# A change to a kernel

A Trainium2 kernel in Tile for eight cores. Each change is traced through the code before it is run; then its result is given, and at the end why.

## The inputs

From the reference program:

~~~python
kernel_name = 'mk_seq_postln_d1_jaxref_r8_9094c1'
~~~

The reference program's inputs, by name, type and shape, before any split over the cores:

~~~text
L0_attn_x: bfloat16 [2, 512, 512]
L0_attn_in_proj_w: bfloat16 [18560, 512]
L0_attn_conv_w: bfloat16 [10240, 1, 4]
L0_attn_conv_b: bfloat16 [10240]
L0_attn_dt_bias: bfloat16 [128]
L0_attn_A_log: bfloat16 [128]
L0_attn_D: bfloat16 [128]
L0_attn_norm_w: bfloat16 [8192]
L0_attn_out_proj_w: bfloat16 [512, 8192]
L0_ffn_lora_A: bfloat16 [8, 16, 512]
L0_ffn_lora_B: bfloat16 [8, 512, 16]
L0_ffn_W: bfloat16 [512, 512]
L0_ffn_bias: bfloat16 [512]
L0_ffn_lora_weights: bfloat16 [8]
~~~

## The kernel

This version passes the check below.

~~~python
import numpy as np
import concourse.bass as bass
import concourse.tile as tile
from concourse import mybir
BF = mybir.dt.bfloat16
F32 = mybir.dt.float32
ALU = mybir.AluOpType
ACT = mybir.ActivationFunctionType
GROUPS = [list(range(8))]
SH = ("core_a", "core_b", "hbm")
NH = 16
CH = 1024
NE = 8
K1 = 7
K2 = 14
NP = 14
def input_shard_spec():
    return {
        "L0_attn_dt_bias": (SH,),
        "L0_attn_A_log": (SH,),
        "L0_attn_D": (SH,),
        "L0_attn_norm_w": (SH,),
        "L0_attn_out_proj_w": (None, SH),
    }
def _consts():
    k = np.arange(128)
    tri = (k[:, None] <= k[None, :]).astype(np.float32)
    ident = np.eye(128, dtype=np.float32)
    t = (k % 32) // 4
    j = k % 4
    isl = t < 3
    iss = (t >= 3) & (t < 6)
    isn = t >= 6
    m = np.zeros((128, 16), np.float32)
    m[:, 0] = -np.isin(t, [1, 2, 4, 5]).astype(np.float32)
    m[:, 1] = -np.isin(t, [2, 5]).astype(np.float32)
    for jj in range(4):
        m[:, 2 + jj] = isl * (j == jj)
        m[:, 6 + jj] = (~isl) * (j == jj)
    m[:, 10] = -1.0 * iss + 1.0 * isn
    m[:, 11] = 1.0 * isl
    i32 = np.zeros((128, 32), np.float32)
    i32[k, k % 32] = 1.0
    kk = k % 32
    sp = np.arange(32)
    ml = np.where(((kk[:, None] < 31) & (kk[:, None] < sp[None, :])) | (kk[:, None] == 31), -1e30, 0.0).astype(np.float32)
    mr = np.zeros((128, 224), np.float32)
    mr[:, 0:96] = (kk == 31)[:, None]
    mr[:, 96:128] = (kk[:, None] == sp[None, :]) & (kk < 31)[:, None]
    sel = np.zeros((128, 64), np.float32)
    sel[k, k % 16] = 1.0
    sel[k, 48 + k % 16] = 1.0
    f = np.concatenate([tri, ident, m], axis=1)
    b = np.concatenate([ident, i32, ml, mr, sel], axis=1).astype(mybir.dt.np(BF))
    return f, b
def kernel(tc, ins, outs):
    nc = tc.nc
    out = outs[0]
    x = ins["L0_attn_x"]
    w_in = ins["L0_attn_in_proj_w"]
    conv_w = ins["L0_attn_conv_w"]
    conv_b = ins["L0_attn_conv_b"]
    cf, cb = _consts()
    cdram = nc.inline_tensor(cf, name="ssd_consts")
    bdram = nc.inline_tensor(cb, name="ssd_consts_b")
    from contextlib import ExitStack
    with ExitStack() as es:
        cp = es.enter_context(tc.sbuf_pool(name="persist", bufs=1))
        wk = es.enter_context(tc.sbuf_pool(name="work", bufs=2))
        ps = es.enter_context(tc.psum_pool(name="ps", bufs=8))
        dr = es.enter_context(tc.tile_pool(name="dram", bufs=1, space=bass.MemoryType.DRAM))
        def bank(dt=F32, cols=512, p=128):
            return ps.tile([p, cols], dt, name="bk", tag="bk")
        def k1(shape, dt, name):
            return wk.tile(shape, dt, name=name, tag="k1", bufs=K1)
        def k2(shape, dt, name):
            return wk.tile(shape, dt, name=name, tag="k2", bufs=K2)
        es.enter_context(
            tc.manual_schedule(
                engines={mybir.EngineType.PE, mybir.EngineType.Activation, mybir.EngineType.DVE, mybir.EngineType.Pool}
            )
        )
        xT = cp.tile([128, 4, 1024], BF, name="xT")
        xf = x[:, :, :].flatten_outer_dims()
        def tload(o, i, eng=None):
            (eng or nc.sync).dma_start_transpose(out=o, in_=i)
        cst = cp.tile([128, 272], F32, name="cst")
        cstb = cp.tile([128, 480], BF, name="cstb")
        nc.scalar.preload_act_table_set("natural_log_exp_and_others")
        nc.gpsimd.dma_start(out=cstb[:], in_=bdram[:, :])
        tload(xT[:, :, 0:512], xf[0:512, :])
        pid = nc.partition_id()
        wdtT = cp.tile([128, 4, 16], BF, name="wdtT")
        whP = cp.tile([128, 4, 2, 4, 4, 32], BF, name="whP")
        wgT = cp.tile([128, 4, 1024], BF, name="wgT")
        wbT = cp.tile([128, 4, 128], BF, name="wbT")
        wcT = cp.tile([128, 4, 128], BF, name="wcT")
        wfT = cp.tile([128, 4, 512], BF, name="wfT")
        whN = cp.tile([128, 8, 512], BF, name="whN", tag="wT")
        for c in range(2):
            nc.scalar.dma_start(
                out=whN[:, 2 * c:2 * c + 2, :], in_=w_in[bass.ds(pid * 1024 + (8192 + 256 * c), 256), :].rearrange("(b p) c -> p b c", p=128)
            )
        tload(wdtT[:], w_in[bass.ds(pid * 16 + 18432, 16), :])
        tload(xT[:, :, 512:1024], xf[512:1024, :])
        tload(whN[:, 4:8, :], w_in[bass.ds(pid * 1024 + (8192 + 512), 512), :])
        tload(wbT[:], w_in[bass.ds(pid * 128 + 16384, 128), :])
        tload(wcT[:, :, 0:96], w_in[bass.ds(pid * 128 + (17408 + 32), 96), :])
        tload(wcT[:, :, 96:128], w_in[bass.ds(pid * 128 + 17408, 32), :])
        for c in range(4):
            tload(wgT[:, :, 256 * c:256 * c + 256], w_in[bass.ds(pid * 1024 + (256 * c), 256), :])
        tri = cst[:, 0:128]
        ident = cst[:, 128:256]
        msk = cst[:, 256:272]
        identb = cstb[:, 0:128]
        i32b = cstb[:, 128:160]
        mskb = cstb[:, 160:416]
        sels = [cstb[:, 416:448], cstb[:, 448:480]]
        def whperm(g, dve=(0, 2)):
            if g == 1:
                for kt in range(4):
                    src = whN[:, 4 + kt, :].rearrange("p (i j r) -> p j i r", i=4, j=4)
                    nc.gpsimd.tensor_copy(whP[:, kt, g], src)
                return
            pts = [bank(BF, 512) for _ in range(4)]
            for hf in range(2):
                for kt in range(4):
                    for i in (2 * hf, 2 * hf + 1):
                        nc.tensor.transpose(pts[kt][:, 128 * i:128 * i + 128], whN[:, 4 * g + i, 128 * kt:128 * kt + 128], identb)
            for kt in range(4):
                src = pts[kt][:].rearrange("p (i j r) -> p j i r", i=4, j=4)
                if kt not in dve:
                    nc.scalar.copy(whP[:, kt, g], src)
                else:
                    nc.vector.tensor_copy(whP[:, kt, g], src)
        hb = cp.tile([128, 32], BF, name="hb")
        nc.gpsimd.dma_start(out=hb[:, 0:16], in_=ins["L0_attn_dt_bias"][:].partition_broadcast(128))
        nc.gpsimd.dma_start(out=hb[:, 16:32], in_=ins["L0_attn_A_log"][:].partition_broadcast(128))
        nc.gpsimd.dma_start(out=cst[:], in_=cdram[:, :])
        sm = cp.tile([128, 66], BF, name="sm")
        CB, DD, NW, WP, CBB, WB = 0, 8, 16, 24, 56, 58
        for i in range(4):
            for g in range(2):
                nc.gpsimd.dma_start(
                    out=sm[32 * i:32 * i + 32, WP + 16 * g:WP + 16 * g + 16].rearrange("r (j k) -> r j k", k=4),
                    in_=conv_w[bass.ds(pid * 1024 + (512 * g + 128 * i), 128), 0, :].rearrange("(j r) k -> r j k", r=32),
                )
        for q, base in enumerate((8192, 9216)):
            nc.gpsimd.dma_start(out=sm[:, CBB + q:CBB + q + 1], in_=conv_b[bass.ds(pid * 128 + base, 128)].unsqueeze(1), allow_slow_non_contiguous=True)
            sp = 32 * q
            nc.gpsimd.dma_start(out=sm[0:128 - sp, WB + 4 * q:WB + 4 * q + 4], in_=conv_w[bass.ds(pid * 128 + (base + sp), 128 - sp), 0, :])
            if sp:
                nc.gpsimd.dma_start(out=sm[128 - sp:128, WB + 4 * q:WB + 4 * q + 4], in_=conv_w[bass.ds(pid * 128 + base, sp), 0, :])
        nc.gpsimd.dma_start(out=sm[:, CB:CB + 8], in_=conv_b[bass.ds(pid * 1024, 1024)].rearrange("(b p) -> p b", p=128), allow_slow_non_contiguous=True)
        for h in range(2):
            nc.gpsimd.dma_start(
                out=sm[64 * h:64 * h + 64, DD:DD + 8],
                in_=ins["L0_attn_D"][:].rearrange("(b t) -> t b", t=2)[h, :].partition_broadcast(64),
                allow_slow_non_contiguous=True,
            )
        nc.gpsimd.dma_start(out=sm[:, NW:NW + 8], in_=ins["L0_attn_norm_w"][:].rearrange("(b p) -> p b", p=128), allow_slow_non_contiguous=True)
        idb = cp.tile([97, 96], BF, name="idb")
        preR = cp.tile([128, NP, 516], BF, name="preR")
        onesb = cp.tile([128, 128], BF, name="onesb")
        nc.vector.memset(onesb[:], 1.0)
        nc.vector.memset(preR[:, :, 0:4], 0.0)
        def warm(n):
            pw_ = bank()
            for _ in range(n):
                nc.tensor.matmul(pw_[:].rearrange("p (a l) -> p a l", l=128), onesb[:], onesb[:].unsqueeze(1).to_broadcast([128, 4, 128]), start=True, stop=True)
        warm(9)
        epsT = cp.tile([128, 1], F32, name="epsT")
        nc.vector.memset(epsT[:], 1e-5)
        onesf = cp.tile([128, 128], F32, name="onesf")
        nc.vector.memset(onesf[:], 1.0)
        strict = cp.tile([128, 128], F32, name="strict")
        expA = cp.tile([128, 16], F32, name="expA")
        nc.scalar.activation(expA[:], hb[:, 16:32], ACT.Exp)
        smf = cp.tile([128, 66], F32, name="smf")
        dgw = cp.tile([128, 32, 32], BF, name="dgw")
        dgb = cp.tile([128, 8, 32], BF, name="dgb")
        def conv_consts():
            nc.gpsimd.tensor_copy(smf[:], sm[:])
            nc.gpsimd.tensor_tensor(
                out=dgw[:],
                in0=i32b.unsqueeze(1).to_broadcast([128, 32, 32]),
                in1=sm[:, WP:WP + 32].unsqueeze(2).to_broadcast([128, 32, 32]),
                op=ALU.mult,
            )
            nc.gpsimd.tensor_tensor(
                out=dgb[:],
                in0=i32b.unsqueeze(1).to_broadcast([128, 8, 32]),
                in1=sm[:, WB:WB + 8].unsqueeze(2).to_broadcast([128, 8, 32]),
                op=ALU.mult,
            )
        xcm = cp.tile([128, 8, 1024], BF, name="xcm")
        xtm = cp.tile([128, 2, 4, 1024], BF, name="xtm")
        sg = cp.tile([128, 8, 1024], BF, name="sg")
        bcm = cp.tile([128, 1024], BF, name="bcm")
        ccm = cp.tile([128, 1024], BF, name="ccm")
        btm = cp.tile([128, 2, 4, 128], BF, name="btm")
        dram_eA = [dr.tile([4, 16, 128], BF, name=f"eAd{b}") for b in range(2)]
        st = {}
        reps = []
        for b in range(2):
            arep = k2([128, 16, 8, 4], F32, "arep")
            lrep = k1([128, 16, 8, 4], BF, "lrep")
            nc.vector.memset(arep[:, :, 6:8, :], 0.0)
            nc.vector.memset(lrep[:, :, 0:6, :], 0.0)
            reps.append((arep, lrep))
        def dt_a(b):
            s = st[b] = dict(E={})
            pd = bank()
            for z in range(4):
                for kt in range(4):
                    nc.tensor.matmul(
                        pd[:, 16 * z:16 * z + 16], xT[:, kt, 512 * b + 128 * z:512 * b + 128 * z + 128], wdtT[:, kt, :], start=kt == 0, stop=kt == 3
                    )
            r = wk.tile([128, 4, 16], F32, name="r", bufs=1)
            nc.vector.tensor_tensor(
                out=r[:], in0=pd[:, 0:64].rearrange("p (z h) -> p z h", h=16), in1=hb[:, 0:16].unsqueeze(1).to_broadcast([128, 4, 16]), op=ALU.add
            )
            na = wk.tile([128, 4, 16], F32, name="na", bufs=1)
            nc.vector.scalar_tensor_tensor(out=na[:], in0=r[:], scalar=-1.0, in1=r[:], op0=ALU.mult, op1=ALU.min)
            nc.scalar.activation(na[:], na[:], ACT.Exp)
            nc.scalar.activation(na[:], na[:], ACT.Ln, bias=1.0)
            dt = cp.tile([128, 4, 16], F32, name=f"dt{b}")
            nc.vector.scalar_tensor_tensor(out=dt[:], in0=r[:], scalar=0.0, in1=na[:], op0=ALU.max, op1=ALU.add)
            nc.vector.tensor_scalar(out=dt[:], in0=dt[:], scalar1=100.0, scalar2=0.0, op0=ALU.min, op1=ALU.max)
            s["dt"] = dt
        def dt_a2(b):
            s = st[b]
            dt = s["dt"]
            arep, lrep = reps[b]
            ln = wk.tile([128, 4, 16], F32, name="ln", bufs=1)
            nc.vector.tensor_scalar(out=ln[:], in0=dt[:], scalar1=1e-18, scalar2=None, op0=ALU.max)
            nc.scalar.activation(ln[:], ln[:], ACT.Ln)
            dtA = wk.tile([128, 4, 16], F32, name="dtA", bufs=2)
            nc.vector.scalar_tensor_tensor(
                out=dtA[:], in0=dt[:], scalar=-1.0, in1=expA[:].unsqueeze(1).to_broadcast([128, 4, 16]), op0=ALU.mult, op1=ALU.mult
            )
            nc.vector.tensor_copy(arep[:, :, 0:6, :], dtA[:].rearrange("p z (q j) -> p (z q) j", j=4).unsqueeze(2).to_broadcast([128, 16, 6, 4]))
            lnv = ln[:].rearrange("p z (q j) -> p (z q) j", j=4)
            nc.vector.tensor_copy(lrep[:, :, 6, :], lnv)
            nc.vector.tensor_tensor(out=lrep[:, :, 7, :], in0=lnv, in1=lrep[:, :, 6, :], op=ALU.subtract)
            s.update(dtA=dtA, arep=arep, lrep=lrep)
        def dt_b1(b):
            s = st[b]
            pv = bank()
            af = s["arep"][:].rearrange("p a t j -> p (a t j)")
            lf = s["lrep"][:].rearrange("p a t j -> p (a t j)")
            for z in range(4):
                nc.tensor.matmul(pv[:, 128 * z:128 * z + 128], af[:, 128 * z:128 * z + 128], tri, start=True, stop=False)
                nc.tensor.matmul(pv[:, 128 * z:128 * z + 128], lf[:, 128 * z:128 * z + 128], identb, start=False, stop=True)
            hi = k1([128, 512], BF, "hi")
            nc.scalar.copy(hi[:], pv[:])
            s.update(hi=hi, pv=pv)
            pw = bank()
            dtAf = s["dtA"][:].rearrange("p z h -> p (z h)")
            nc.tensor.matmul(pw[:, 0:64], strict[:], dtAf, start=True, stop=True)
            nc.tensor.matmul(pw[:, 64:128], onesf[:], dtAf, start=True, stop=True)
            s["pw"] = pw
        def dt_b1c(b):
            s = st[b]
            pv, pw, hi = s["pv"], s["pw"], s["hi"]
            s["r1"] = r1 = k2([128, 512], F32, "r1")
            nc.vector.scalar_tensor_tensor(out=r1[:], in0=hi[:], scalar=msk[:, 0:1], in1=pv[:], op0=ALU.mult, op1=ALU.add)
            ear = k1([128, 512], BF, "ear")
            nc.scalar.activation(ear[:], pv[:], ACT.Exp)
            for q in range(4):
                nc.sync.dma_start(
                    out=dram_eA[b][:, 4 * q:4 * q + 4, :].rearrange("z h l -> h z l"), in_=ear[32 * q:32 * q + 4, :].rearrange("h (z l) -> h z l", l=128)
                )
            ew = wk.tile([128, 128], F32, name="ew", bufs=2)
            nc.scalar.activation(ew[:], pw[:, 0:128], ACT.Exp)
            s.update(ew=ew)
        def dt_b2(b):
            s = st[b]
            ew = s["ew"]
            r1 = s["r1"]
            mid = k1([128, 512], BF, "mid")
            nc.vector.tensor_copy(mid[:], r1[:])
            val = k1([128, 512], BF, "val")
            nc.vector.scalar_tensor_tensor(out=val[:], in0=mid[:], scalar=msk[:, 1:2], in1=r1[:], op0=ALU.mult, op1=ALU.add)
            s1 = k1([128, 512], BF, "s1")
            nc.vector.tensor_scalar(out=s1[:], in0=val[:], scalar1=msk[:, 10:11], scalar2=msk[:, 11:12], op0=ALU.mult, op1=ALU.add)
            mv = wk.tile([128, 4, 4, 128], BF, name=f"mv{b}", tag="eab")
            for jj in range(4):
                nc.vector.tensor_scalar(
                    out=mv[:, :, jj, :], in0=val[:].rearrange("p (z l) -> p z l", l=128),
                    scalar1=msk[:, 2 + jj:3 + jj], scalar2=msk[:, 6 + jj:7 + jj], op0=ALU.mult, op1=ALU.add,
                )
            w = cp.tile([128, 4, 16], BF, name=f"w{b}")
            nc.vector.tensor_tensor(out=w[:], in0=ew[:, 0:64].rearrange("p (z h) -> p z h", h=16), in1=s["dt"][:], op=ALU.mult)
            dcy = cp.tile([128, 4, 16], F32, name=f"dcy{b}")
            nc.vector.tensor_copy(dcy[:], ew[:, 64:128].rearrange("p (z h) -> p z h", h=16))
            s.update(w=w, dcy=dcy, mv=mv, s1=s1)
        def decay(b, z):
            s = st[b]
            e = wk.tile([128, 16, 128], BF, name="e", bufs=NE)
            bks = [bank() for _ in range(4)]
            for i in range(4):
                for q in range(4):
                    nc.tensor.matmul(
                        bks[q][32 * i:32 * i + 32, :].rearrange("p (h l) -> p h l", l=128),
                        mskb[32 * q:32 * q + 32, 0:32],
                        mskb[32 * q:32 * q + 32, 128 - 32 * i:256 - 32 * i].unsqueeze(1).to_broadcast([32, 4, 128]),
                        start=True, stop=False, tile_position=(32 * q, 32 * i), skip_group_check=True,
                    )
            for q in range(4):
                rr = slice(32 * q, 32 * q + 32)
                nc.tensor.matmul(bks[q][:], s["s1"][rr, 128 * z:128 * z + 128], s["mv"][rr, z].rearrange("p j l -> p (j l)"), start=False, stop=True, tile_position=(32 * q, 0), skip_group_check=True)
            for q in range(4):
                nc.scalar.activation(e[:, 4 * q:4 * q + 4, :], bks[q][:].rearrange("p (h l) -> p h l", l=128), ACT.Exp)
            s["E"][z] = e
        slots = list(range(NP))
        pres = {}
        def proj(key, lhs, b, act=False):
            p_ = bank()
            for kt in range(4):
                nc.tensor.matmul(p_[:], lhs(kt), xT[:, kt, 512 * b:512 * b + 512], start=kt == 0, stop=kt == 3)
            k = slots.pop(0)
            if act == "later":
                pres[key] = k
                return lambda: nc.scalar.copy(preR[:, k, 4:516], p_[:])
            if act:
                nc.scalar.copy(preR[:, k, 4:516], p_[:])
            else:
                nc.vector.tensor_copy(preR[:, k, 4:516], p_[:])
            pres[key] = k
        def proj_x(b, g, j, act=False):
            return proj((b, g, j), lambda kt: whP[:, kt, g, j].rearrange("p i r -> p (i r)"), b, act)
        def proj_bc(b, q):
            proj((b, "bc", q), lambda kt: (wbT, wcT)[q][:, kt, :], b)
        def conv_x(b, g):
            bs = 512 * b
            os_ = [bank() for _ in range(4)]
            for k in range(4):
                for i in range(4):
                    for j in range(4):
                        nc.tensor.matmul(
                            os_[i][32 * j:32 * j + 32, :],
                            dgw[32 * i:32 * i + 32, 16 * g + 4 * j + k, :],
                            preR[32 * i:32 * i + 32, pres[(b, g, j)], 1 + k:513 + k],
                            start=k == 0, stop=k == 3, tile_position=(32 * i, 32 * j),
                        )
            slots.extend(pres[(b, g, j)] for j in range(4))
            for i in range(4):
                blk = 4 * g + i
                nc.scalar.activation(xcm[:, blk, bs:bs + 512], os_[i][:], ACT.Silu, bias=smf[:, CB + blk:CB + blk + 1])
                nc.sync.dma_start_transpose(out=xtm[:, b, :, 128 * blk:128 * blk + 128], in_=xcm[:, blk, bs:bs + 512])
        def scale_D(b):
            for blk in range(8):
                sl = xcm[:, blk, 512 * b:512 * b + 512]
                nc.vector.tensor_scalar(out=sl, in0=sl, scalar1=smf[:, DD + blk:DD + blk + 1], scalar2=None, op0=ALU.mult)
        def conv_bc(b):
            bs = 512 * b
            os_ = [bank(), bank()]
            for k in range(4):
                for i in range(4):
                    for q in range(2):
                        j = (i + q) % 4
                        nc.tensor.matmul(
                            os_[q][32 * j:32 * j + 32, :],
                            dgb[32 * i:32 * i + 32, 4 * q + k, :],
                            preR[32 * i:32 * i + 32, pres[(b, "bc", q)], 1 + k:513 + k],
                            start=k == 0, stop=k == 3, tile_position=(32 * i, 32 * j),
                        )
            slots.extend(pres[(b, "bc", q)] for q in range(2))
            for q, dst in enumerate((bcm, ccm)):
                nc.scalar.activation(dst[:, bs:bs + 512], os_[q][:], ACT.Silu, bias=smf[:, CBB + q:CBB + q + 1])
            nc.sync.dma_start_transpose(out=btm[:, b], in_=bcm[:, bs:bs + 512])
        def gate(b, blks):
            bs = 512 * b
            for blk in blks:
                p_ = bank()
                for kt in range(4):
                    nc.tensor.matmul(p_[:], wgT[:, kt, 128 * blk:128 * blk + 128], xT[:, kt, bs:bs + 512], start=kt == 0, stop=kt == 3)
                nc.scalar.activation(sg[:, blk, bs:bs + 512], p_[:], ACT.Silu)
        recvA = cp.tile([96, 512], BF, name="recvA")
        recvB = [cp.tile([128, 512], BF, name=f"recvB{j}") for j in range(2)]
        def rslot(b, z):
            c = 4 * b + z
            return recvA[16 * c:16 * c + 16, :]
        T = {}
        def bz(c):
            return c // 4, c % 4
        def S_(c):
            b, z = bz(c)
            c0 = 512 * b + 128 * z
            pS = bank()
            nc.tensor.matmul(pS[:, 0:128], bcm[:, c0:c0 + 128], ccm[:, c0:c0 + 128], start=True, stop=True)
            S = wk.tile([128, 128], BF, name="S", bufs=4)
            nc.scalar.copy(S[:], pS[:, 0:128])
            T["S", c] = S
        def M_(c):
            if c > 7:
                return
            b, z = bz(c)
            e = st[b]["E"][z]
            nc.vector.tensor_tensor(out=e[:], in0=e[:], in1=T["S", c][:].unsqueeze(1).to_broadcast([128, 16, 128]), op=ALU.mult)
        def C_(c):
            b, z = bz(c)
            if z == 0:
                return
            c0 = 512 * b + 128 * z
            eab = wk.tile([128, 16, 128], BF, name="eab", tag="eab")
            nc.sync.dma_start(out=eab[:].rearrange("p h l -> p (h l)"), in_=dram_eA[b][z].rearrange("h l -> (h l)").partition_broadcast(128))
            nc.vector.tensor_tensor(out=eab[:], in0=eab[:], in1=ccm[:, c0:c0 + 128].unsqueeze(1).to_broadcast([128, 16, 128]), op=ALU.mult)
            T["C", c] = eab
        def xs_(c):
            b, z = bz(c)
            if z == 3 or c > 7:
                return
            xs = k2([128, 16, 64], BF, "xs")
            nc.gpsimd.tensor_tensor(
                out=xs[:], in0=xtm[:, b, z, :].rearrange("p (h c) -> p h c", c=64), in1=st[b]["w"][:, z, :].unsqueeze(2).to_broadcast([128, 16, 64]), op=ALU.mult
            )
            T["xs", c] = xs
        def tmp_(c):
            b, z = bz(c)
            if z == 0 or z == 3:
                return
            tmp = k2([128, 16, 64], BF, "ptmp")
            nc.gpsimd.tensor_tensor(
                out=tmp[:], in0=T["prev", c][:].rearrange("p (h c) -> p h c", c=64), in1=st[b]["dcy"][:, z, :].unsqueeze(2).to_broadcast([128, 16, 64]), op=ALU.mult
            )
            T["tmp", c] = tmp
        def st_(c, dve=False):
            b, z = bz(c)
            if z == 3 or c > 7:
                return
            nprev = k2([128, 1024], BF, "prev")
            for hf in range(2):
                pst = bank()
                nc.tensor.matmul(pst[:], btm[:, b, z, :], T["xs", c][:, 8 * hf:8 * hf + 8, :].rearrange("p h c -> p (h c)"), start=True, stop=True)
                if dve:
                    nc.vector.tensor_copy(nprev[:, 512 * hf:512 * hf + 512], pst[:])
                else:
                    nc.scalar.copy(nprev[:, 512 * hf:512 * hf + 512], pst[:])
            T["prev", c + 1] = nprev
        def pa_(c):
            b, z = bz(c)
            if z == 3 or z == 0 or c > 7:
                return
            p = T["prev", c + 1]
            for hf in range(2):
                o_ = p[:, 512 * hf:512 * hf + 512]
                nc.vector.tensor_tensor(out=o_, in0=o_, in1=T["tmp", c][:, 8 * hf:8 * hf + 8, :].rearrange("p h c -> p (h c)"), op=ALU.add)
        def Y_(c):
            b, z = bz(c)
            M = st[b]["E"][z]
            y = [k1([128, 4, 128], BF, "y") for _ in range(2)]
            for hf in range(2):
                pY = bank()
                for pr in range(4):
                    blk = 4 * hf + pr
                    for t in range(2):
                        h = 2 * blk + t
                        nc.tensor.matmul(
                            pY[64 * t:64 * t + 64, 128 * pr:128 * pr + 128], xtm[:, b, z, 64 * h:64 * h + 64], M[:, h, :],
                            start=True, stop=z == 0, tile_position=(0, 64 * t),
                        )
                    if z > 0:
                        for t in range(2):
                            h = 2 * blk + t
                            nc.tensor.matmul(
                                pY[64 * t:64 * t + 64, 128 * pr:128 * pr + 128], T["prev", c][:, 64 * h:64 * h + 64], T["C", c][:, h, :],
                                start=False, stop=True, tile_position=(0, 64 * t),
                            )
                nc.scalar.copy(y[hf][:], pY[:].rearrange("p (a l) -> p a l", l=128))
            T["y", c] = y
        def g_(c):
            b, z = bz(c)
            c0 = 512 * b + 128 * z
            y = T["y", c]
            g = k2([128, 8, 128], BF, "g")
            for hf in range(2):
                nc.vector.tensor_tensor(out=y[hf][:], in0=y[hf][:], in1=xcm[:, 4 * hf:4 * hf + 4, c0:c0 + 128], op=ALU.add)
            for hf in range(2):
                nc.vector.tensor_tensor(out=g[:, 4 * hf:4 * hf + 4, :], in0=y[hf][:], in1=sg[:, 4 * hf:4 * hf + 4, c0:c0 + 128], op=ALU.mult)
            T["g", c] = g
        def sq_(c, dve=False):
            g2 = k2([128, 8, 128], BF, "g2")
            if dve:
                nc.vector.tensor_tensor(out=g2[:], in0=T["g", c][:], in1=T["g", c][:], op=ALU.mult)
            else:
                nc.scalar.activation(g2[:], T["g", c][:], ACT.Square)
            T["g2", c] = g2
        rsT = cp.tile([128, 8], F32, name="rsT")
        def pq_(c):
            pq = bank()
            for blk in range(8):
                nc.tensor.matmul(pq[:, 0:1], T["g2", c][:, blk, :], onesb[:, 0:1], start=blk == 0, stop=blk == 7)
            if c < 3:
                nc.vector.tensor_scalar(out=rsT[:, c:c + 1], in0=pq[:, 0:1], scalar1=1.0 / 1024.0, scalar2=1e-5, op0=ALU.mult, op1=ALU.add)
            T["pq", c] = pq
        def rs_(c, n=1):
            if c < 3:
                nc.scalar.activation(rsT[:, c:c + n], rsT[:, c:c + n], ACT.Ln)
            else:
                nc.scalar.activation(rsT[:, c:c + 1], T["pq", c][:, 0:1], ACT.Ln, scale=1.0 / 1024.0, bias=epsT[:])
            nc.scalar.activation(rsT[:, c:c + n], rsT[:, c:c + n], ACT.Exp, scale=-0.5)
        def po_(c, blks=range(8)):
            if blks[0] == 0:
                T["po", c] = bank()
            po = T["po", c]
            for blk in blks:
                nc.tensor.matmul(po[:], T["g", c][:, blk, :], woT[:, blk, :], start=blk == 0, stop=blk == 7)
        def pt_(c, dve=False):
            part = wk.tile([128, 512], BF, name="part", bufs=6)
            st[c // 4]["part", c % 4] = part
            if dve:
                nc.vector.tensor_scalar(out=part[:], in0=T["po", c][:], scalar1=rsT[:, c:c + 1], scalar2=None, op0=ALU.mult)
                return
            nc.scalar.activation(part[:], T["po", c][:], ACT.Copy, scale=rsT[:, c:c + 1])
        def reduce(*bz, stream=None):
            ros = [rslot(*k) for k in bz]
            parts = [st[b]["part", z] for b, z in bz]
            with tc.collective(replica_groups=GROUPS, shared_outs=ros, shared_ins=[p[:] for p in parts], sems=1, **(dict(stream=stream) if stream else {})) as cc:
                (sem,) = cc.sems
                inc = 0
                for ro, part in zip(ros, parts):
                    inc += cc.remote_dma_broadcast_einops(ro, part[:], remote_sem=sem, reduce="R (S p) n -> S p n", op=ALU.add)
                cc.wait_inc(sem, inc, acquire=ros, acquire_for_writing=[p[:] for p in parts])
        def exchange(z):
            part, ro = st[1]["part", z], recvB[z - 2]
            with tc.collective(replica_groups=GROUPS, shared_outs=[ro[:]], sems=1) as cc:
                (sem,) = cc.sems
                inc = cc.remote_dma_broadcast_einops(ro[:], part[:], remote_sem=sem, rearrange="R (S p) n -> S (R p) n")
                cc.wait_inc(sem, inc, acquire=[ro[:]])
        def ln_mean(src, P):
            bst = wk.tile([P, 6], F32, name="bst")
            nc.vector.bn_stats(bst[:], src)
            mvr = wk.tile([P, 2], F32, name="mvr", bufs=4)
            nc.vector.bn_aggr(mvr[:], bst[:])
            return mvr, bst
        def ln_stats(src, P):
            return ln_rstd(ln_mean(src, P)[0], P)
        def ln_rstd(mvr, P):
            rstd = wk.tile([P, 1], F32, name="rstd", bufs=4)
            nc.scalar.activation(rstd[:], mvr[:, 1:2], ACT.Ln, bias=epsT[0:P, :])
            nc.scalar.activation(rstd[:], rstd[:], ACT.Exp, scale=-0.5)
            return mvr, rstd
        def ln_apply(src, dst, k):
            mvr, rstd = k
            nc.vector.tensor_scalar(out=dst, in0=src, scalar1=mvr[:, 0:1], scalar2=rstd[:, 0:1], op0=ALU.subtract, op1=ALU.mult)
        PARTS = [(recvA, 96, 0), (None, 32, 6)]
        every = [xT[lo:hi, :, :].rearrange("p k (h f) -> p (k h) f", f=512) for lo, hi in ((32, 128), (0, 32))]
        xres = []
        fs = {}
        def fa1(i):
            rc, P, c0 = PARTS[i]
            x1 = k1([P + 1, 512], BF, "x1")
            nc.vector.tensor_copy(x1[P:P + 1, :], biasb[0:1, :])
            v = k2([P, 512], F32, "v")
            nc.vector.tensor_tensor(out=v[:], in0=rc[:], in1=xres[i][:], op=ALU.add)
            fs[i] = (v, ln_mean(v[:], P)[0], x1)
        def fa2(i):
            rc, P, c0 = PARTS[i]
            v, mvr, x1 = fs[i]
            k = ln_rstd(mvr, P)
            ln_apply(v[:], x1[0:P, :], k)
            fs[i] = x1
        def fb1(i):
            rc, P, c0 = PARTS[i]
            x1 = fs[i]
            pt = bank(BF, 512)
            for kt in range(4):
                nc.tensor.transpose(pt[:, P * kt:P * kt + P], x1[0:P, 128 * kt:128 * kt + 128], identb[0:P, 0:P])
            x1T = k1([128, 4 * P], BF, "x1T")
            nc.vector.tensor_copy(x1T[:], pt[:, 0:4 * P])
            fs[i] = (x1, x1T)
        def fb2(i):
            rc, P, c0 = PARTS[i]
            x1, x1T = fs[i]
            pf = bank()
            nc.tensor.matmul(pf[0:P, :], idb[:], x1[:], start=True, stop=False)
            for kt in range(4):
                nc.tensor.matmul(pf[0:P, :], x1T[:, P * kt:P * kt + P], wfT[:, kt, :], start=False, stop=kt == 3)
            fs[i] = pf
        tl = {}
        def tail_pre():
            vb, vq, vt = bank(), bank(), bank()
            i32 = identb[0:32, 0:32]
            for q in range(4):
                gp = slice(32 * q, 32 * q + 32)
                nc.tensor.matmul(vb[gp, :], i32, xres[1][:], start=True, stop=False, tile_position=(0, 32 * q), skip_group_check=True)
            for q in range(4):
                gp = slice(32 * q, 32 * q + 32)
                nc.tensor.matmul(vq[gp, 0:128], i32, xres[1][:, 128 * q:128 * q + 128], start=True, stop=False, tile_position=(0, 32 * q), skip_group_check=True)
            for kt in range(4):
                nc.tensor.matmul(vt[:, 32 * kt:32 * kt + 32], xres[1][:, 128 * kt:128 * kt + 128], i32, start=kt == 0, stop=False, skip_group_check=True)
            tl.update(vb=vb, vq=vq, vt=vt)
        def tail_add(j):
            r_, sl = recvB[j], sels[j]
            for kt in range(4):
                nc.tensor.matmul(tl["vt"][:, 32 * kt:32 * kt + 32], r_[:, 128 * kt:128 * kt + 128], sl, start=False, stop=j == 1, skip_group_check=True)
            for q in range(4):
                gp = slice(32 * q, 32 * q + 32)
                nc.tensor.matmul(tl["vb"][gp, :], sl, r_[:], start=False, stop=j == 1, tile_position=(0, 32 * q), skip_group_check=True)
            for q in range(4):
                gp = slice(32 * q, 32 * q + 32)
                nc.tensor.matmul(tl["vq"][gp, 0:128], sl, r_[:, 128 * q:128 * q + 128], start=False, stop=False, tile_position=(0, 32 * q), skip_group_check=True)
        def tail_vt():
            vts = k1([128, 128], BF, "vts")
            nc.vector.tensor_copy(vts[:], tl["vt"][:, 0:128])
            tl["vts"] = vts
        def tail_stats():
            tl["r"] = rms(tl["vb"][:], 128)
        def tail_ffn():
            for kt in range(4):
                for q in range(4):
                    nc.tensor.matmul(
                        tl["vq"][32 * q:32 * q + 32, 0:128], tl["vts"][:, 32 * kt:32 * kt + 32], wfT[:, kt, 128 * q:128 * q + 128],
                        start=False, stop=kt == 3, tile_position=(0, 32 * q), skip_group_check=True,
                    )
        biasg, fold = strict, onesf
        def tail_consts():
            for q in range(4):
                nc.gpsimd.tensor_copy(biasg[32 * q:32 * q + 32, :], biasb[:, 128 * q:128 * q + 128])
            nc.gpsimd.tensor_copy(fold[:].rearrange("p (q r) -> p q r", r=32), i32b.unsqueeze(1).to_broadcast([128, 4, 32]))
        def tail_v2():
            v2 = k2([128, 128], F32, "v2")
            nc.vector.scalar_tensor_tensor(out=v2[:], in0=tl["vq"][:, 0:128], scalar=tl["r"][:, 0:1], in1=biasg[:], op0=ALU.mult, op1=ALU.add)
            j_ = k1([128, 128], BF, "junk")
            ssq = wk.tile([128, 1], F32, name="ssq")
            nc.scalar.activation(j_[:], v2[:], ACT.Square, accum_out=ssq[:])
            pz = bank()
            nc.tensor.matmul(pz[:, 0:1], fold[:], ssq[:], start=True, stop=True)
            fs[1] = (v2, rstd_of(pz[:, 0:1], 128))
        def tail_apply():
            v2, k = fs[1]
            y = k1([32, 512], BF, "yo")
            for q in range(4):
                gp = slice(32 * q, 32 * q + 32)
                o_ = y[:, 128 * q:128 * q + 128]
                if q % 2:
                    nc.scalar.activation(o_, v2[gp, :], ACT.Copy, scale=k[gp, 0:1])
                else:
                    nc.vector.tensor_scalar(out=o_, in0=v2[gp, :], scalar1=k[gp, 0:1], scalar2=None, op0=ALU.mult)
            fs[1] = y
        def center(t, P):
            mvr, _ = ln_mean(t, P)
            nc.vector.tensor_scalar(out=t, in0=t, scalar1=mvr[:, 0:1], scalar2=None, op0=ALU.subtract)
        def center_x():
            center(xres[1][:], 32)
        def rms(src, P):
            j_ = k1([P, 512], BF, "junk")
            ssq = wk.tile([P, 1], F32, name="ssq")
            nc.scalar.activation(j_[:], src, ACT.Square, accum_out=ssq[:])
            return rstd_of(ssq[:], P)
        def rstd_of(ssq, P):
            rstd = wk.tile([P, 1], F32, name="rstd", bufs=4)
            nc.scalar.activation(rstd[:], ssq, ACT.Ln, scale=1.0 / 512.0, bias=epsT[0:P, :])
            nc.scalar.activation(rstd[:], rstd[:], ACT.Exp, scale=-0.5)
            return rstd
        rsum = cp.tile([128, 8], F32, name="rsum")
        def wo_sum(*blks):
            for blk in blks:
                j_ = k1([128, 512], BF, "junk")
                nc.scalar.activation(j_[:], woT[:, blk, :], ACT.Copy, scale=1.0 / 512.0, accum_out=rsum[:, blk:blk + 1])
        def wo_scale():
            for blk in range(8):
                nc.vector.tensor_scalar(
                    out=woT[:, blk, :], in0=woT[:, blk, :], scalar1=rsum[:, blk:blk + 1], scalar2=smf[:, NW + blk:NW + blk + 1], op0=ALU.subtract, op1=ALU.mult
                )
        def fd1(i):
            rc, P, c0 = PARTS[i]
            pf = fs[i]
            fs[i] = (pf[0:P, :], rms(pf[0:P, :], P))
        def fd2a(i):
            rc, P, c0 = PARTS[i]
            v2, k = fs[i]
            y = k1([P, 512], BF, "yo")
            nc.vector.tensor_scalar(out=y[:], in0=v2, scalar1=k[:, 0:1], scalar2=None, op0=ALU.mult)
            fs[i] = y
        def fd2b(i):
            rc, P, c0 = PARTS[i]
            y = fs[i]
            dst = every[i]
            cuts = ((0, 32), (32, 96)) if i == 0 else ((0, 32),)
            with tc.collective(replica_groups=GROUPS, shared_outs=[dst], sems=len(cuts), stream=("ag", i)) as cc:
                incs = [
                    cc.remote_dma_broadcast_einops(dst[lo:hi], y[lo:hi, :], remote_sem=cc.sems[j], repeat="R p f -> S p R f")
                    for j, (lo, hi) in enumerate(cuts)
                ]
                for j, (lo, hi) in enumerate(cuts):
                    cc.wait_inc(cc.sems[j], incs[j], acquire=[dst[lo:hi]])
            of = out[:, :, :].flatten_outer_dims()
            for z in range(P // 16):
                (nc.scalar if i and z % 2 else nc.sync).dma_start(
                    out=of[128 * (c0 + z):128 * (c0 + z) + 128, :].rearrange("(r p) f -> p r f", p=16),
                    in_=dst[16 * z:16 * z + 16],
                )
        def late_loads():
            for i, (_, P, c0) in enumerate(PARTS):
                t_ = cp.tile([P, 512], BF, name=f"xres{i}")
                for z in range(P // 16):
                    nc.gpsimd.dma_start(out=t_[16 * z:16 * z + 16, :], in_=xf[bass.ds(pid * 16 + 128 * (c0 + z), 16), :])
                xres.append(t_)
        def ffn_loads():
            loA = cp.tile([128, 512], BF, name="loA")
            nc.gpsimd.dma_start(out=loA[:], in_=ins["L0_ffn_lora_A"][:, :, :].flatten_outer_dims())
            loB = cp.tile([128, 4, 8, 16], BF, name="loB")
            for o in range(4):
                nc.gpsimd.dma_start(out=loB[:, o], in_=ins["L0_ffn_lora_B"][:, 128 * o:128 * o + 128, :].rearrange("n o r -> o n r"))
            lwb = cp.tile([128, 8], BF, name="lwb")
            nc.gpsimd.dma_start(out=lwb[:], in_=ins["L0_ffn_lora_weights"][:].partition_broadcast(128))
            biasb = cp.tile([32, 512], BF, name="biasb")
            nc.gpsimd.dma_start(out=biasb[:], in_=ins["L0_ffn_bias"][:].partition_broadcast(32))
            return loA, loB, lwb, biasb
        loBc = cp.tile([128, 4, 8, 16], BF, name="loBc")
        def ffn_a():
            nc.gpsimd.tensor_scalar(out=lwb[:], in0=lwb[:], scalar1=2.0, scalar2=None, op0=ALU.mult)
            for o in range(4):
                nc.gpsimd.tensor_tensor(out=loBc[:, o], in0=loB[:, o], in1=lwb[:].unsqueeze(2).to_broadcast([128, 8, 16]), op=ALU.mult)
        def ffn_b():
            plo = bank(BF, 512)
            for o in range(4):
                nc.tensor.transpose(plo[:, 128 * o:128 * o + 128], loBc[:, o].rearrange("p n r -> p (n r)"), identb)
            loBT = k1([128, 512], BF, "loBT")
            nc.vector.tensor_copy(loBT[:], plo[:])
            center(loBT[:], 128)
            return loBT
        def ffn_c(loBT, kts):
            for kt in kts:
                pwf = bank()
                nc.tensor.matmul(pwf[:], loA[:, 128 * kt:128 * kt + 128], loBT[:], start=True, stop=True)
                nc.vector.tensor_tensor(out=wfT[:, kt, :], in0=pwf[:], in1=wfT[:, kt, :], op=ALU.add)
        def gates(b, *blks):
            gate(b, blks)
        whperm(0)
        proj_x(0, 0, 0, True)
        dt_a(0)
        dt_a2(0)
        nc.vector.tensor_scalar(out=strict[:], in0=tri, scalar1=-1.0, scalar2=1.0, op0=ALU.mult, op1=ALU.add)
        proj_x(0, 0, 1, True)
        dt_a(1)
        ev = proj_x(0, 0, 2, "later")
        dt_b1(0)
        dt_a2(1)
        ev()
        whperm(1)
        proj_x(0, 0, 3, True)
        dt_b1c(0)
        dt_b2(0)
        woT = cp.tile([128, 8, 512], BF, name="woT", tag="wT")
        tload(woT[:], ins["L0_attn_out_proj_w"][:, :])
        tload(wfT[:], ins["L0_ffn_W"][:, :])
        dt_b1(1)
        dt_b1c(1)
        dt_b2(1)
        proj_x(1, 0, 0, True)
        decay(0, 0)
        proj_x(1, 0, 1)
        proj_x(0, 1, 0)
        decay(0, 1)
        proj_x(0, 1, 1)
        decay(0, 2)
        proj_x(0, 1, 2)
        conv_consts()
        decay(0, 3)
        proj_x(0, 1, 3)
        proj_bc(0, 0)
        late_loads()
        loA, loB, lwb, biasb = ffn_loads()
        decay(1, 0)
        proj_bc(0, 1)
        decay(1, 1)
        decay(1, 2)
        proj_x(1, 0, 2)
        decay(1, 3)
        proj_x(1, 0, 3)
        nc.scalar.preload_act_table_set("silu_and_others")
        ffn_a()
        center(biasb[:], 32)
        nc.gpsimd.tensor_copy(idb[0:96, :], identb[0:96, 0:96])
        nc.gpsimd.memset(idb[96:97, :], 1.0)
        tail_consts()
        center(wfT[:, 0, :], 128)
        conv_x(0, 0)
        loBT = ffn_b()
        proj_x(1, 1, 0)
        center(wfT[:, 1, :], 128)
        gates(0, 0)
        wo_sum(0, 1, 2, 3)
        proj_x(1, 1, 1)
        center(wfT[:, 2, :], 128)
        conv_x(0, 1)
        ffn_c(loBT, (0, 1))
        proj_x(1, 1, 2)
        center(wfT[:, 3, :], 128)
        gates(0, 1)
        proj_x(1, 1, 3)
        conv_bc(0)
        wo_sum(4, 5, 6, 7)
        ffn_c(loBT, (2, 3))
        gates(0, 2, 3)
        wo_scale()
        gates(0, 4, 5)
        center_x()
        xs_(0)
        xs_(1)
        xs_(2)
        for c in range(4):
            S_(c)
        M_(0)
        C_(1)
        M_(1)
        gates(0, 6, 7)
        conv_x(1, 0)
        st_(0, True)
        proj_bc(1, 0)
        proj_bc(1, 1)
        scale_D(0)
        def it(c, *fill):
            if c < 7:
                if c > 0:
                    C_(c + 1)
                if c + 2 != 2:
                    xs_(c + 2)
                tmp_(c + 1)
            Y_(c)
            st_(c + 1)
            for f in fill[:1]:
                f()
            g_(c)
            pa_(c + 1)
            M_(c + 2)
            for f in fill[1:]:
                f()
        def f0():
            conv_x(1, 1)
        def f1():
            conv_bc(1)
            gates(1, 0, 1)
        def f2():
            sq_(0)
            for c in range(4, 8):
                S_(c)
            gates(1, 2, 3)
            sq_(1)
            gates(1, 4)
            for rc, P in ((recvA, 96), (recvB[0], 128), (recvB[1], 128)):
                nc.gpsimd.tensor_copy(rc[:, 0:8], xtm[0:P, 1, 3, :].rearrange("p (k c) -> p k c", c=128)[:, :, 0])
                nc.gpsimd.tensor_copy(rc[:, 8:9], btm[0:P, 1, 3, 0:1])
        def f3():
            pq_(0)
            gates(1, 5, 6)
            sq_(2)
            pq_(1)
            gates(1, 7)
            scale_D(1)
        it(0, f0)
        it(1, f1)
        it(2, f2)
        def f3b():
            sq_(3)
            nc.scalar.preload_act_table_set("natural_log_exp_and_others")
            po_(0)
            pq_(2)
            po_(1)
            rs_(0, 3)
            pt_(0)
            pt_(1)
        it(3, f3, f3b)
        def f4():
            pq_(3)
            rs_(3)
            po_(2)
            pt_(2)
        def f4b():
            sq_(4)
            po_(3)
            pt_(3)
        it(4, f4, f4b)
        C_(6)
        tmp_(6)
        Y_(5)
        reduce((0, 0), (0, 1), (0, 2), (0, 3))
        st_(6)
        pq_(4)
        rs_(4)
        po_(4)
        M_(7)
        g_(5)
        pa_(6)
        C_(7)
        pt_(4)
        sq_(5)
        reduce((1, 0), stream=("rs", 0))
        Y_(6)
        po_(5, range(6))
        pq_(5)
        rs_(5)
        po_(5, range(6, 8))
        g_(6)
        pt_(5)
        reduce((1, 1), stream=("rs", 1))
        Y_(7)
        sq_(6)
        g_(7)
        sq_(7)
        po_(6, range(6))
        pq_(6)
        rs_(6)
        po_(6, range(6, 8))
        fa1(0)
        pt_(6, True)
        exchange(2)
        po_(7, range(3))
        pq_(7)
        fa2(0)
        rs_(7)
        po_(7, range(3, 8))
        pt_(7)
        exchange(3)
        fb1(0)
        tail_pre()
        fb2(0)
        fd1(0)
        tail_add(0)
        tail_add(1)
        tail_vt()
        fd2a(0)
        tail_stats()
        tail_ffn()
        fd2b(0)
        tail_v2()
        tail_apply()
        fd2b(1)
~~~

## The check

Each version is built for the chip and then run in the instruction-level simulator with its race detector on. The run must end, and the outputs must be finite and agree with the reference within bounds. A version can fail by a data race, a semaphore race, a deadlock, NaN or inf, wrong values, a read of memory that it has not written, or a refusal by the build. The simulator fills memory that was never written with NaN and refuses most reads of bytes that still belong to an earlier tile. Tile gives a tile its slot at its first write; tiles of one tag take their slots in the order in which the code first writes them, while other ready work may be reordered; a deadlock over slots is found when the kernel is built. The race detector takes semaphore waits and drains, with what follows from them, as order. Queue order serves between TensorE's matmuls and transposes, except in the row-tile case below; on another engine it does not order a compute instruction's write after an earlier compute instruction's read, whatever the distance. It also counts as data races, when nothing orders them, two engines on one PSUM bank and 32-partition quadrant, reads included; two matmuls from different row tiles of one tiling mode into one bank and quadrant; and two Pool instructions in which different Q7 cores both read or both write the same 16 partitions, the cores being counted from each operand's start partition. A wait on an engine's compute instruction covers its earlier compute instructions. Most reads of SBUF or PSUM bytes last written under another tensor's name are refused, padding included.

## Change 1, to the kernel above

~~~diff
--- before.py
+++ after.py
@@ -571,13 +571,22 @@
             x1T = k1([128, 4 * P], BF, "x1T")
             nc.vector.tensor_copy(x1T[:], pt[:, 0:4 * P])
             fs[i] = (x1, x1T)
+        def lora_down(xt, P):
+            pl = bank()
+            for kt in range(4):
+                nc.tensor.matmul(pl[:, 0:P], loA[:, kt, :], xt(kt), start=kt == 0, stop=kt == 3)
+            lo = wk.tile([128, P], BF, name="lo", bufs=1)
+            nc.vector.tensor_copy(lo[:], pl[:, 0:P])
+            return lo
         def fb2(i):
             rc, P, c0 = PARTS[i]
             x1, x1T = fs[i]
             pf = bank()
             nc.tensor.matmul(pf[0:P, :], idb[:], x1[:], start=True, stop=False)
+            lo = lora_down(lambda kt: x1T[:, P * kt:P * kt + P], P)
             for kt in range(4):
-                nc.tensor.matmul(pf[0:P, :], x1T[:, P * kt:P * kt + P], wfT[:, kt, :], start=False, stop=kt == 3)
+                nc.tensor.matmul(pf[0:P, :], x1T[:, P * kt:P * kt + P], wfT[:, kt, :], start=False, stop=False)
+            nc.tensor.matmul(pf[0:P, :], lo[:], loBT[:], start=False, stop=True)
             fs[i] = pf
         tl = {}
         def tail_pre():
@@ -609,12 +618,18 @@
         def tail_stats():
             tl["r"] = rms(tl["vb"][:], 128)
         def tail_ffn():
+            lo = lora_down(lambda kt: tl["vts"][:, 32 * kt:32 * kt + 32], 32)
             for kt in range(4):
                 for q in range(4):
                     nc.tensor.matmul(
                         tl["vq"][32 * q:32 * q + 32, 0:128], tl["vts"][:, 32 * kt:32 * kt + 32], wfT[:, kt, 128 * q:128 * q + 128],
-                        start=False, stop=kt == 3, tile_position=(0, 32 * q), skip_group_check=True,
+                        start=False, stop=False, tile_position=(0, 32 * q), skip_group_check=True,
                     )
+            for q in range(4):
+                nc.tensor.matmul(
+                    tl["vq"][32 * q:32 * q + 32, 0:128], lo[:], loBT[:, 128 * q:128 * q + 128],
+                    start=False, stop=True, tile_position=(0, 32 * q), skip_group_check=True,
+                )
         biasg, fold = strict, onesf
         def tail_consts():
             for q in range(4):
@@ -673,7 +688,7 @@
             rc, P, c0 = PARTS[i]
             v2, k = fs[i]
             y = k1([P, 512], BF, "yo")
-            nc.vector.tensor_scalar(out=y[:], in0=v2, scalar1=k[:, 0:1], scalar2=None, op0=ALU.mult)
+            nc.scalar.activation(y[:], v2, ACT.Copy, scale=k[:, 0:1])
             fs[i] = y
         def fd2b(i):
             rc, P, c0 = PARTS[i]
@@ -700,8 +715,8 @@
                     nc.gpsimd.dma_start(out=t_[16 * z:16 * z + 16, :], in_=xf[bass.ds(pid * 16 + 128 * (c0 + z), 16), :])
                 xres.append(t_)
         def ffn_loads():
-            loA = cp.tile([128, 512], BF, name="loA")
-            nc.gpsimd.dma_start(out=loA[:], in_=ins["L0_ffn_lora_A"][:, :, :].flatten_outer_dims())
+            loA = cp.tile([128, 4, 128], BF, name="loA")
+            tload(loA[:], ins["L0_ffn_lora_A"][:, :, :].flatten_outer_dims())
             loB = cp.tile([128, 4, 8, 16], BF, name="loB")
             for o in range(4):
                 nc.gpsimd.dma_start(out=loB[:, o], in_=ins["L0_ffn_lora_B"][:, 128 * o:128 * o + 128, :].rearrange("n o r -> o n r"))
@@ -719,15 +734,10 @@
             plo = bank(BF, 512)
             for o in range(4):
                 nc.tensor.transpose(plo[:, 128 * o:128 * o + 128], loBc[:, o].rearrange("p n r -> p (n r)"), identb)
-            loBT = k1([128, 512], BF, "loBT")
+            loBT = cp.tile([128, 512], BF, name="loBT")
             nc.vector.tensor_copy(loBT[:], plo[:])
             center(loBT[:], 128)
             return loBT
-        def ffn_c(loBT, kts):
-            for kt in kts:
-                pwf = bank()
-                nc.tensor.matmul(pwf[:], loA[:, 128 * kt:128 * kt + 128], loBT[:], start=True, stop=True)
-                nc.vector.tensor_tensor(out=wfT[:, kt, :], in0=pwf[:], in1=wfT[:, kt, :], op=ALU.add)
         def gates(b, *blks):
             gate(b, blks)
         whperm(0)
@@ -788,14 +798,12 @@
         proj_x(1, 1, 1)
         center(wfT[:, 2, :], 128)
         conv_x(0, 1)
-        ffn_c(loBT, (0, 1))
         proj_x(1, 1, 2)
         center(wfT[:, 3, :], 128)
         gates(0, 1)
         proj_x(1, 1, 3)
         conv_bc(0)
         wo_sum(4, 5, 6, 7)
-        ffn_c(loBT, (2, 3))
         gates(0, 2, 3)
         wo_scale()
         gates(0, 4, 5)
~~~

### Trace

1. The hunks in order.
 - `lora_down` is new. It takes one `bank()` (`pl`) and one `wk` tile `lo` ([128, P] BF, bufs=1).
 - `fb2` calls it, and adds a closing matmul `lo`×`loBT` into `pf`.
 - `tail_ffn` calls it with P=32, and adds four matmuls into `vq`.
 - `fd2a` moves its scaling from DVE to ACT.
 - `ffn_loads` makes `loA` [128, 4, 128], loaded by `tload`.
 - `ffn_b` moves `loBT` from tag k1 to pool `cp`.
 - `ffn_c` and its two calls go.

2. Algebra of the new path. The removed code added `loA[:, 128kt..].T @ loBT` to `wfT[:, kt, :]`, with `loA` rows being nr. Now `tload` gives `loA[p, kt, nr] = A[nr, 128kt+p]`. In `lora_down`, lhsT `loA[:, kt, :]` is [128 features, 128 nr] and rhs `xt(kt)` is [128 features, P], so `pl` is [128 nr, P]. Then `lo[:]` as lhsT [128, P] with rhs `loBT[:]` [128, 512] gives [P, 512], which fits `pf[0:P, :]`. `loBT` is centred over its 512 outputs and each `wfT` slice is centred on its own, so the sum stays centred. Rounding `lo` to bf16 is comparable with the former rounding of the merged `wfT`. The values agree.

3. Are the names bound at the call? `loA` is assigned from `ffn_loads()` and `loBT` from `ffn_b()`, both in `kernel`'s scope and both before `fb2(0)`. `lora_down`, `fb2` and `tail_ffn` read them as closure variables. The writers are the transposing DMA for `loA` and `tensor_copy` plus `center` for `loBT`. `loA` is bf16, 128 rows, destination SBUF, issued from SP: legal for a DMA transpose, and on the same stream as the other `tload` calls.

4. PSUM groups. `pf` opens with `start=True` on the `idb` matmul, then `pl` opens with its own start while `pf` is unfinished. Does the second start clear the first group's bits? The Trainium skill's PSUM page limits the clear to the bank holding the output, and two live tiles have separate banks. `pf` continues with `start=False` for kt 0..3, then `lo`. In `tail_ffn`, kt=0..3 and q=0..3 accumulate in `vq`, and the final q=0..3 matmuls write partitions 32q..32q+31, with the same K=128 row tile and columns as before. The bits were set by `tail_pre`. This is sound.

5. Banks counted backwards, as a ring of eight. Before `pl` in `fb2` come pf, vt, vq, vb, pt, pq(7), po(7), pq(6); the last is released after `rs_(6)`. For the second `pl`, eight back is po(7), read by `pt_(7)`, earlier. For `pz`, eight back is pq(7), read by `rs_(7)`. No cycle arises.

6. The `lo` slot. Trip one is 96 columns, 192 bytes; trip two is 32 columns, 64 bytes. The second first write is the DVE copy in `tail_ffn`, which waits for `fb2`'s last matmul. That matmul needs only the first DVE copy. PE queue order has `fb2` first, so the wait resolves. The second read covers only the 64 bytes just written.

7. `fd2a` on ACT. `v2` is `pf[0:P, :]` in PSUM, the output is bf16 in SBUF, and the scale is a [96, 1] fp32 SBUF operand; `pt_` uses the same form. `k` comes from ACT's Exp, so a same-engine wait is needed, and Tile draws it from the tile accesses. `Copy` is in every table set. PE has finished `pf` by then. No conflict on the bank.

8. Tag k1 has one tile fewer (`loBT` at 1024 bytes). Later k1 tiles then wait for the same or an older tile. The slot size stays 1024 bytes because of `lrep`, so removing `loBT` from it returns no space: 7 slots remain.

9. Space: `cp` grows by 1024 bytes and `wk` by 192. Does it still fit? Sum of `cp` per partition after the change.
 - xT 8192, cst 1088, cstb 960, wdtT 128, whP 8192, wgT 8192, wbT+wcT 2048, wfT 4096, wT 8192: 41088.
 - hb 64, sm 160 (padded to 32), idb 192, preR 14464 (padded), onesb 256, epsT 32, onesf+strict 1024, expA 64, smf 288: 16544, running 57632.
 - dgw 2048, dgb 512, xcm, xtm, sg 49152, bcm+ccm+btm 6144: 57856, running 115488.
 - recvA+recvB 3072, dt 512, w 256, dcy 512, rsT+rsum 64, loBc 1024, xres 2048: 7488, running 122976.
 - loA 1024, loB 1024, lwb 32, biasb 1024, loBT 1024: 4128, total 127104.

10. Sum of `wk`: r, na, ln 768; dtA 512; ew 1024; tag eab 2×4096 = 8192; e 8×4096 = 32768; S 1024; part 6144; bst 64, mvr 128, rstd 128, ssq 64; k1 7×1024 = 7168; k2 14×2048 = 28672; lo 192. Total 86848.

11. Together 127104 + 86848 = 213952 bytes. The Trainium skill's SBUF page gives 224 KiB less 16 KiB of DMA-descriptor scratch, about 208 KiB usable, which is 212992 bytes. The new total is 960 bytes over. The version before the change is 213952 − 1024 − 192 = 212736 bytes, 256 under, which agrees with its passing. Without padding the new sum is still about 213.8 thousand bytes, over the limit. Both pools stay open for the whole kernel through `ExitStack`, so neither can lend space to the other. `loBT` alone already exceeds the 256 bytes left.

12. Weighing. The dataflow, accumulation flags, banks, slots and ACT operand all close. What remains is certain on every schedule and is met at build time: the persistent `loBT` together with `lo` takes SBUF past its usable size. The only doubt is the exact limit the allocator applies; the 256-byte fit of the earlier version speaks for 208 KiB. The forecast is a refusal by the build for lack of SBUF space.

Verdict before the run: the build refuses it (chance of passing: 14 in 100).

### Result

The version was refused by the build.

~~~text
ValueError: Not enough space for pool "work" with 84.8125 kb per partition, max_allocated=0 in MemoryType.SB. There was 83.71875 kb per partition left
Pool allocated at kernel.py:78
~~~

## Trying a fix

Steps 9 to 11 found it: 84.8125 kb is step 10's 86848 bytes for "work"; 83.71875 kb is 85728, so 1120 are missing. `loBT` and `lo` added 1216. Both need existing space: `loBc`, dead after its transposes, and a k1 slot.

~~~diff
--- before.py
+++ after.py
@@ -576,5 +576,5 @@
             for kt in range(4):
                 nc.tensor.matmul(pl[:, 0:P], loA[:, kt, :], xt(kt), start=kt == 0, stop=kt == 3)
-            lo = wk.tile([128, P], BF, name="lo", bufs=1)
+            lo = k1([128, P], BF, "lo")
             nc.vector.tensor_copy(lo[:], pl[:, 0:P])
             return lo
@@ -726,14 +726,14 @@
             nc.gpsimd.dma_start(out=biasb[:], in_=ins["L0_ffn_bias"][:].partition_broadcast(32))
             return loA, loB, lwb, biasb
-        loBc = cp.tile([128, 4, 8, 16], BF, name="loBc")
+        loBc = cp.tile([128, 512], BF, name="loBc")
         def ffn_a():
             nc.gpsimd.tensor_scalar(out=lwb[:], in0=lwb[:], scalar1=2.0, scalar2=None, op0=ALU.mult)
             for o in range(4):
-                nc.gpsimd.tensor_tensor(out=loBc[:, o], in0=loB[:, o], in1=lwb[:].unsqueeze(2).to_broadcast([128, 8, 16]), op=ALU.mult)
+                nc.gpsimd.tensor_tensor(out=loBc[:, 128 * o:128 * o + 128].rearrange("p (n r) -> p n r", r=16), in0=loB[:, o], in1=lwb[:].unsqueeze(2).to_broadcast([128, 8, 16]), op=ALU.mult)
         def ffn_b():
             plo = bank(BF, 512)
             for o in range(4):
-                nc.tensor.transpose(plo[:, 128 * o:128 * o + 128], loBc[:, o].rearrange("p n r -> p (n r)"), identb)
-            loBT = cp.tile([128, 512], BF, name="loBT")
+                nc.tensor.transpose(plo[:, 128 * o:128 * o + 128], loBc[:, 128 * o:128 * o + 128], identb)
+            loBT = loBc
             nc.vector.tensor_copy(loBT[:], plo[:])
             center(loBT[:], 128)
~~~

"work" falls to 86656 bytes and the space left rises to 86752, 96 to spare. The copy into `loBc` follows the transposes through `plo`. The first `lo` takes a k1 slot seven back, a `y` of chunk 5; the second takes that of `x1`, whose last reader is the `idb` matmul, so no cycle arises. The remaining risk is a second fault in the change that the refusal hid, such as the transposed load of `loA` or the rounding of `lo`. Chance of passing: 86 in 100.

The patched version passed the check.

The run confirms that both pools fit and that the outputs agree. It does not test the two hunks singly, and the patched version was not run on a chip. The patch cures the fault for the check and keeps the low-rank path whole. It gives up the separate `lo` slot, so k1 tiles turn over sooner. `loB`, last read in `ffn_a`, could have held `loBT` too.

## Why change 1 failed

Pools open together must fit together in SBUF's usable bytes per partition; the trace took the size from the Trainium skill's SBUF page, and the message shows the build refusing pools that do not fit. Before the change `loBT` lay inside an existing `k1` slot, and no `lo` existed, so neither asked for space of its own. After it they ask for 1216 bytes where 96 were free.

On a chip. The build refuses this version, so no program exists and nothing reaches a chip.

The trace in hindsight. The forecast was right, for the right cause; steps 9 to 11 decided it. The "work" total of step 10 is exact.

Step 11 is false in three figures:
- "The new total is 960 bytes over": the message gives 1120.
- "256 under": the message implies 86752 − 86656 = 96.
- "about 213.8 thousand bytes" unpadded: padding is 392 bytes, so 213560.

With 85728 left, the 127104 of step 9 implies a budget of 212832, which is 160 below the 212992 of step 11. The printed code does not account for those 160 bytes.

Step 12 repeats the 256-byte fit as evidence for a 208 KiB limit; that figure is false there too. Its doubt about the exact limit is settled as far as it matters: less is left for the two pools than the trace assumed. `loBT` alone is too much, as stated, but so is `lo`, by the same arithmetic; neither was run alone. The patched version passed with both moved into existing space.

To carry over. When a change moves a tile out of a shared tag into a persistent pool, gives it a tag of its own, or enlarges a slot, add up all pools open together, in padded bytes, against the budget. In a kernel this full, even a 192-byte tile can exceed what remains.
